# A change to a kernel

A Trainium2 kernel in raw Bass. Each change is traced through the code before it is run; then its result is given, and at the end why.

## The inputs

From the reference program:

~~~python
kernel_name = 'mk_gps_d1_gnn_r8_096f5d'
~~~

The reference program's inputs, by name, type and shape:

~~~text
x: float32 [1250, 512]
src: int32 [40000]
dst: int32 [40000]
L0_gnn_gate_W: float32 [512, 4]
L0_gnn_gate_b: float32 [4]
L0_gnn_Wl: float32 [4, 2, 512, 512]
L0_gnn_bl: float32 [4, 2, 512]
L0_gnn_Wr: float32 [4, 2, 512, 512]
L0_mix_ln1_g: float32 [2, 512]
L0_mix_ln1_b: float32 [2, 512]
L0_mix_ln2_g: float32 [2, 512]
L0_mix_ln2_b: float32 [2, 512]
L0_mix_Wq: float32 [2, 512, 512]
L0_mix_bq: float32 [2, 512]
L0_mix_Wk: float32 [2, 512, 512]
L0_mix_bk: float32 [2, 512]
L0_mix_Wv: float32 [2, 512, 512]
L0_mix_bv: float32 [2, 512]
L0_mix_Wo: float32 [2, 512, 512]
L0_mix_bo: float32 [2, 512]
L0_mix_proj: float32 [2, 256, 64]
L0_mix_W1: float32 [2, 512, 2048]
L0_mix_b1: float32 [2, 2048]
L0_mix_W2: float32 [2, 2048, 512]
L0_mix_b2: float32 [2, 512]
~~~

## The kernel

This version passes the check below. Parts that the changes do not touch are left out, as marked.

~~~python
from contextlib import ExitStack
import numpy as np
import concourse.bass as bass
from concourse import mybir
F32 = mybir.dt.float32
F32R = mybir.dt.float32r
F16 = mybir.dt.float16
BF16 = mybir.dt.bfloat16
I32 = mybir.dt.int32
ACT = mybir.ActivationFunctionType
ALU = mybir.AluOpType
X = mybir.AxisListType.X
MAX_REDUCE = bass.bass_isa.ReduceOp.max
N, D, E = 1250, 512, 40000
T = 10
P = N // T
K = D // 128
CHUNKS = ((0, 500), (500, 500), (1000, 250))
GROUPS3 = ((0, 4), (4, 8), (8, 10))
CE = 125
NC = E // CE
CQ, CR = 4, NC // 4
# ... lines 23 to 26 left out
GW = DG * T
# ... lines 28 to 32 left out
EXPERTS = 4
DEPTH, HEADS, DH, M = 2, 8, 64, 256
PAIRS = HEADS // 2
FF = 2048
FT = FF // 128
NORM = float(DH) ** -0.25
# ... lines 39 to 44 stand in the diff
class OnChip:
    pass
def tile(t):
    return slice(t * P, (t + 1) * P)
def emit_norm_stats(nc, vec, act_done, std_ready, seen, src, st, mv, rstd, std):
    for t in range(T):
        last = nc.vector.bn_stats(st[:, t, :], src[:, t, :])
    vec.drain()
    for t in range(T):
        last = nc.vector.bn_aggr(mv[:, t, :], st[:, t, :])
    last.then_inc(std_ready, 1)
    vec.wait_ge(act_done, seen)
    nc.vector.reciprocal(rstd[:], std[:])
    vec.drain()
def stage_normalise_and_index(nc, m, x, src, dst, xn_dram):
    with ExitStack() as ctx:
        def sb(name, shape, dt=F32):
            return ctx.enter_context(nc.sbuf_tensor(name, shape, dt))
        def sem(name):
            return ctx.enter_context(nc.semaphore(name))
        x_in = nc.alloc_sbuf_tensor_at("x_in", [P, T, D], F32, offset=m.at_parts)
        st = sb("st0", [P, T, 6])
        mv = sb("mv0", [P, T, 2])
        std = sb("std0", [P, T])
        rstd = sb("rstd0", [P, T])
        edge_i = sb("edge_i", [CR, 2, CQ, CE], I32)
        edge_f = sb("edge_f", [CR, 2, CQ, CE])
        src_tile = sb("src_tile", [CR, CQ, CE])
        src_row = sb("src_row", [CR, CQ, CE])
        key = sb("key", [CR, CQ, CE])
# ... lines 75 to 90 left out
        x_loaded = [sem("x_loaded0"), sem("x_loaded1")]
        edges_loaded = sem("edges_loaded")
        consts_made = sem("consts_made")
        ident_cleared = sem("ident_cleared")
        var_ready = sem("var_ready")
        std_made = sem("std_made")
        xn_ready = sem("xn_ready")
        xn_turned = sem("xn_turned")
        xnT_copied = sem("xnT_copied")
        keys_ready = sem("keys_ready")
        keys_turned = sem("keys_turned")
# ... lines 102 to 104 left out
        xv = x.rearrange("(t p) d -> p t d", p=P)
        H = T // 2
# ... lines 107 to 116 stand in the diff
            @block.gpsimd
            def _(pool):
                pool.memset(m.ident[:], 0.0).then_inc(ident_cleared, 1)
                pool.wait_ge(ident_cleared, 1)
                pool.affine_select(out=m.ident[:], in_=m.ident[:], compare_op=ALU.not_equal, fill=1.0,
# ... lines 122 to 124 left out
                pool.iota(step_i[:], pattern=[[0, CQ], [-B, CR // B]], base=-B, channel_multiplier=1).then_inc(consts_made, 1)
# ... lines 126 to 129 left out
                pool.partition_all_reduce(ends_all[:], ends[:], CR, MAX_REDUCE).then_inc(ends_global, 1)
            @block.scalar
            def _(act):
                act.wait_ge(consts_made, 7)
                act.wait_ge(var_ready, 1)
                nc.scalar.activation(std[:], mv[:, :, 1], ACT.Sqrt, bias=m.eps_col[0:P, :]).then_inc(std_made, 1)
                for t in range(T):
                    act.wait_ge(xn_turned, t + 1)
                    nc.scalar.activation(m.xnT[:, :, tile(t)],
                                         m.ps[:, t % 4, 0:D // 128 * P].rearrange("p (k n) -> p k n", k=K),
                                         ACT.Copy).then_inc(xnT_copied, 1)
# ... lines 141 to 152 stand in the diff
                nc.vector.tensor_scalar(src_tile[:], edge_f[:, 0], float(P), None, ALU.is_ge)
                for k in range(2, T):
                    vec.drain()
                    nc.vector.scalar_tensor_tensor(src_tile[:], edge_f[:, 0], float(k * P), src_tile[:], ALU.is_ge, ALU.add)
                vec.drain()
                nc.vector.scalar_tensor_tensor(src_row[:], src_tile[:], -float(P), edge_f[:, 0], ALU.mult, ALU.add)
                nc.vector.scalar_tensor_tensor(key[:], edge_f[:, 1], float(T), src_tile[:], ALU.mult, ALU.add)\
                    .then_inc(keys_ready, 1)
# ... lines 161 to 181 left out
                for n in range(2):
                    nc.vector.tensor_reduce(ends[:, n, :], cand[:, n].rearrange("p q g -> p g q"), X, ALU.max)\
                        .then_inc(ends_local, 1) if n else \
# ... lines 185 to 190 stand in the diff
                nc.vector.tensor_scalar(rng[:, 0], rng[:, 0], float(NB - 1), None, ALU.min)
                vec.drain()
                nc.vector.tensor_tensor(rng[:, 1], ends_all[0:1, 1], rng[:, 0], ALU.subtract)
# ... lines 194 to 210 left out
                vec.wait_ge(keys_turned, 1)
                nc.vector.tensor_copy(m.src_rowT[:], m.ps[0:CE, 4, 0:NC])
                nc.vector.tensor_copy(m.keyT[:], m.ps[0:CE, 5, 0:NC])
# ... lines 214 to 219 stand in the diff
                        pe.wait_ge(xnT_copied, t - 3)
                    for k in range(K):
# ... lines 222 to 232 stand in the diff
        def sb(name, shape, dt):
            return ctx.enter_context(nc.sbuf_tensor(name, shape, dt))
        def sem(name):
            return ctx.enter_context(nc.semaphore(name))
# ... lines 237 to 253 left out
        with nc.Block() as block:
# ... lines 255 to 283 left out
            def _(pe):
                pe.sem_inc(slots_free, SLOTS)
                pe.wait_ge(zeroed, 1)
                with pe.Fori(0, NG // BANKS) as turn:
                    for bank in range(BANKS):
                        g = turn * BANKS + bank
                        acc = m.ps[0:P, bank, 0:GW]
# ... lines 291 to 305 left out
            def _(act):
                act.sem_inc(banks_free, BANKS)
                with act.Fori(0, NC // R // 2) as pair:
                    for half in range(2):
# ... lines 310 to 313 left out
                        nc.scalar.activation(row_hot[:, bass.ds(r * R, R), :], off_squared[:, half], ACT.Relu,
                                             bias=m.ones[0:CE, 0:1], scale=-1.0).then_inc(rows_ready, 1)
                with act.Fori(0, NG // BANKS) as turn:
                    for bank in range(BANKS):
                        g = turn * BANKS + bank
                        act.wait_ge(group_counted, g + 1)
                        act.wait_ge(group_counted, 1)
# ... lines 321 to 327 stand in the diff
        def sem(name):
            return ctx.enter_context(nc.semaphore(name))
        gw = sb("gw", [128, K, EXPERTS])
        gb = sb("gb", [P, EXPERTS])
        lg = sb("lg", [P, T, EXPERTS])
        top = sb("top", [P, T])
        total = sb("total", [P, T])
        gates = sb("gates", [P, EXPERTS, T])
        rank = sb("rank", [P, EXPERTS, T])
# ... lines 337 to 347 stand in the diff
        gate_exp = sem("gate_exp")
# ... lines 349 to 352 left out
        mean_high = sem("mean_high")
# ... lines 354 to 381 stand in the diff
                                last = nc.tensor.matmul(m.ps[0:P, 3, t:t + 1], deg_part[:, tile(t)], m.ones[0:P, 0:1],
                                                        start=True, stop=True)
                            last.then_inc(deg_summed, 1)
                        if n >= RING:
                            pe.wait_ge(mean_ready, n - RING + 1)
# ... lines 387 to 392 left out
            def _(act):
# ... lines 394 to 397 left out
                for n, (f, (c0, cn)) in enumerate(SUMS):
                    act.wait_ge(mean_ready, n + 1)
                    nc.scalar.activation(m.parts[:, MEAN, 0, f, c0:c0 + cn], mean[:, n % 2, 0:cn], ACT.Copy).then_inc(mean_high, 1)
            @block.gpsimd
            def _(pool):
# ... lines 403 to 405 left out
                for n, (f, (c0, cn)) in enumerate(SUMS):
                    pool.wait_ge(mean_high, n + 1)
                    pool.tensor_tensor(m.parts[:, MEAN, 1, f, c0:c0 + cn], mean[:, n % 2, 0:cn],
                                       m.parts[:, MEAN, 0, f, c0:c0 + cn].bitcast(F32), ALU.subtract).then_inc(mean_low, 1)
            @block.vector
            def _(vec):
                nc.vector.tensor_reduce(deg_part[:], m.adjT[:, :, 0:N].rearrange("p s d -> p d s"), X, ALU.add)\
# ... lines 413 to 419 stand in the diff
                vec.drain()
                nc.vector.tensor_tensor(lg[:], lg[:], top[:].unsqueeze(2).to_broadcast([P, T, EXPERTS]), ALU.subtract)\
# ... lines 422 to 435 stand in the diff
                for i, (d0, dn) in enumerate(CHUNKS):
                    nc.vector.tensor_reduce(top_chunk[:, i:i + 1], m.ps[0:1, i, 0:dn], X, ALU.max)
# ... lines 438 to 441 left out
                for n, (f, (c0, cn)) in enumerate(SUMS):
# ... lines 443 to 445 left out
                    nc.vector.tensor_tensor(mean[:, n % 2, 0:cn], m.ps[:, 4 + n % RING, 0:cn], inv_row[:, c0:c0 + cn],
                                            ALU.mult).then_inc(mean_ready, 1)
# ... lines 448 to 455 left out
                for e in range(EXPERTS):
# ... lines 457 to 464 left out
                    nc.vector.scalar_tensor_tensor(m.gate[:, e, :], rank[:, e, :], 1.5, gates[:, e, :], ALU.is_lt, ALU.mult)
def emit_split_product(nc, out, lhs, rhs, first, last):
    lhs_high, lhs_low = lhs
    rhs_high, rhs_low = rhs
# ... lines 469 to 477 stand in the diff
    ORDER = (("first", 0), ("first", 1), ("second", 0), ("first", 2), ("second", 1), ("second", 2))
    with ExitStack() as ctx:
        def sb(name, shape, dt=F32):
            return ctx.enter_context(nc.sbuf_tensor(name, shape, dt))
        def sem(name):
            return ctx.enter_context(nc.semaphore(name))
# ... lines 484 to 486 left out
        bl1 = sb("bl1", [128, EXPERTS * K])
        bl2 = sb("bl2", [P, D])
        BLOCK_BYTES, G_BYTES = K * D * 4, T * D * 4
        at_h = -(-nc.sbuf_base // 64) * 64
# ... lines 491 to 496 stand in the diff
        hT = place("hT", [128, 2, 2, K, CHUNKS[0][1]], F32R, at_h)
        w2 = place("w2", [128, 2, 2, K, D], F32R, at_g)
        w1 = place("w1", [128, 2, 2, K, D], F32R, at_w1)
        landing = place("w_landing", [128, LAND, K, D], F32, at_land)
        adj = place("adj", [P, T, N], F32R, m.at_parts)
        at_acc = m.at_parts + -(-T * N * 4 // 64) * 64
        acc = place("acc", [P, T, D], F32, at_acc)
        g_in = place("g_in", [P, G_RING, D], F32, at_acc + G_BYTES)
        assert at_acc + G_BYTES + G_RING * D * 4 <= m.at_parts + 4 * K * N * 4
# ... lines 506 to 520 stand in the diff
            sem("g_high"), sem("g_low"), sem("out_summed"), sem("out_read"), sem("out_added"), sem("gnn_stored"))
        TILES = [range(*c) for c in GROUPS3]
        with nc.Block() as block:
            @block.sync
            def _(sp):
                def load_block(n):
                    W, layer = (Wl, Wr)[n % 2], n // 2 % 2
                    if n >= LAND:
                        sp.wait_ge(w_split, n - LAND + 1)
                    sp.dma_start(landing[:, n % LAND], W[n // 4, layer].rearrange("(k p) n -> p k n", p=128)).then_inc(landed[n % LAND], 16)
                def store(e, c):
                    for t in TILES[c]:
                        sp.wait_ge(g_staged, e * T + t + 1 + 2)
                        sp.dma_start(g_dram[e, t], staged[:, t % 2, 0]).then_inc(g_stored[t % 2], 16)
                        sp.wait_ge(u_staged, e * T + t + 1 + 2)
                        sp.dma_start(u_dram[e, t], staged[:, t % 2, 1]).then_inc(u_stored[t % 2], 16)
                def load_g(e, t):
                    n = e * T + t
                    if n >= G_RING:
                        sp.wait_ge(g_low, n - G_RING + 1)
                    sp.dma_start(g_in[:, n % G_RING], g_dram[e, t]).then_inc(g_loaded[n % G_RING], 16)
                def load_u(e, t):
                    n = e * T + t
# ... lines 544 to 551 stand in the diff
                load_block(3)
                for e in range(EXPERTS):
                    if e:
                        sp.wait_ge(bl2_used, e)
                    sp.dma_start(bl2[:], bl[e, 1].partition_broadcast(P)).then_inc(bl2_loaded, 16)
# ... lines 557 to 560 left out
                    if e == LAST:
                        sp.wait_ge(h_summed, EXPERTS * HN)
                        sp.dma_start(adj[:].bitcast(F32), adj_dram).then_inc(adj_loaded, 16)
                        for n in range(2):
# ... lines 565 to 571 stand in the diff
                    store(e, 2)
# ... lines 573 to 581 stand in the diff
                            load_g(e + 1, t)
                sp.wait_ge(out_added, EXPERTS * T)
                sp.dma_start(gnn_dram.rearrange("(t p) d -> p t d", p=P), acc[:]).then_inc(gnn_stored, 16)
# ... lines 585 to 646 left out
            def _(act):
                def weight_high(block_n, e):
                    n = block_n % 2
                    act.wait_ge(landed[n], e * 32 + 16 * (block_n // 2 + 1))
                    dst = (w1, w2)[block_n // 2 % 2]
                    nc.scalar.activation(dst[:, n, 0], landing[:, n], ACT.Copy).then_inc(w_high, 1)
                def hidden(e, c):
                    c0, cn = CHUNKS[c]
                    for f in range(K):
                        n = c * K + f
                        act.wait_ge(h_summed, e * HN + (n + 1))
# ... lines 658 to 661 left out
                def stage_g(e, c):
                    for t in TILES[c]:
# ... lines 664 to 669 stand in the diff
                    for layer, c in ORDER:
                        if layer == "first":
# ... lines 672 to 677 stand in the diff
                    act.wait_ge(u_summed, e * T + T)
# ... lines 679 to 682 left out
                weight_high(1, 0)
# ... lines 684 to 696 stand in the diff
                    n = block_n % 2
                    pool.wait_ge(w_high, e * 4 + (block_n + 1))
                    dst = (w1, w2)[block_n // 2 % 2]
                    pool.tensor_tensor(dst[:, n, 1], landing[:, n], dst[:, n, 0].bitcast(F32), ALU.subtract).then_inc(w_split, 1)
                def expert(e, last):
                    weight_low(2, e)
                    weight_low(3, e)
                    for c, (c0, cn) in enumerate(CHUNKS):
                        for f in range(K):
                            n = c * K + f
                            pool.wait_ge(h_high, e * HN + (n + 1))
                            pool.tensor_tensor(hT[:, c % 2, 1, f, 0:cn], tmp[:, n % 2, 0:cn], hT[:, c % 2, 0, f, 0:cn].bitcast(F32),
                                               ALU.subtract).then_inc(h_low, 1)
# ... lines 710 to 725 left out
            def _(vec):
# ... lines 727 to 731 left out
                with vec.Fori(0, EXPERTS) as e:
                    for layer, c in ORDER:
# ... lines 734 to 739 left out
                        else:
                            if c == 0:
                                vec.wait_ge(bl2_loaded, e * 16 + 16)
                            for t in TILES[c]:
                                vec.wait_ge(u_summed, e * T + (t + 1))
                                vec.wait_ge(u_stored[t % 2], e * (16 * T // 2) + 16 * (t // 2 + 1))
                                nc.vector.tensor_tensor(staged[:, t % 2, 1], m.ps[0:P, 4 + t % 2 * 2 + 1, :], bl2[:], ALU.add)\
# ... lines 747 to 754 stand in the diff
                        vec.wait_ge(out_summed, n + 1)
                        vec.wait_ge(u_loaded[n % U_RING], 16 * (n // U_RING + 1))
                        nc.vector.scalar_tensor_tensor(o[:, t % 2, :], m.ps[0:P, t % 2, :], m.inv_col[:, t:t + 1], u_in[:, n % U_RING],
                                                       ALU.mult, ALU.add).then_inc(out_read, 1)
                        vec.drain()
# ... lines 760 to 766 stand in the diff
    W1 = [4 + 2 * b for b in range(QUARTERS)]
    W2 = [5 + 2 * b for b in range(QUARTERS)]
    SLOT = [0, 1, 0, 1] + [0, 1, 2, 3] * (QUARTERS // 2)
    VW = DH + 1
    OUT_TILES = 512 // (2 * VW)
    CW = 6 * K + FT
    xm = m.xm
    with ExitStack() as ctx:
        def sb(name, shape, dt=F32):
            return ctx.enter_context(nc.sbuf_tensor(name, shape, dt))
        def sem(name):
            return ctx.enter_context(nc.semaphore(name))
# ... lines 779 to 792 left out
        st = sb("st1", [P, T, 6])
        mv = sb("mv1", [P, T, 2])
        std = sb("std1", [P, T])
        rstd = sb("rstd1", [P, T])
# ... lines 797 to 804 left out
        eps_feature = sb("eps_feature", [128, 1])
# ... lines 806 to 818 stand in the diff
        kp = place("kp", [P, 2, T, D], F32, at_kp)
        landing = place("landing", [128, K, D], F32, at_kp + 2 * SLOT_BYTES)
        v = place("v", [P, T, HEADS, VW], F32, at_v)
        o = place("o", [P, T, D], F32, at_o)
        z = o
# ... lines 824 to 830 stand in the diff
        var_ready, std_made, z_ready, y_turned = sem("var_ready1"), sem("std_made1"), sem("z_ready"), sem("y_turned")
# ... lines 832 to 841 left out
        wo_summed, wo_added, h_summed, ff_summed, ff_added = (
# ... lines 843 to 847 left out
        HQ = K * len(CHUNKS)
# ... lines 849 to 856 left out
        assert sorted(t for tiles in FEATURES_AT for t in tiles) == list(range(T)) and len(FEATURES_AT) == T + 2
        OUT_GROUPS = [(t, min(t + OUT_TILES, T)) for t in range(0, T, OUT_TILES)]
        NOG = PAIRS * len(OUT_GROUPS)
# ... lines 860 to 866 stand in the diff
                for i in range(DEPTH):
                    blocks = [w[a][i] for a in ("Wq", "Wk", "Wv", "Wo")]
                    for b in range(QUARTERS):
                        blocks += [w["W1"][i, :, b * D:(b + 1) * D], w["W2"][i, b * D:(b + 1) * D, :]]
                    for n, a in enumerate(blocks):
# ... lines 872 to 875 left out
                        sp.dma_start(landing[:], a.rearrange("(k p) n -> p k n", p=128)).then_inc(w_landed, 16)
                        if n == WQ:
# ... lines 878 to 880 left out
                            for c in range(2):
                                sp.dma_start(proj[:, :, c, :], pv).then_inc(proj_loaded, 16)
                            if i:
# ... lines 884 to 889 stand in the diff
                    return slots[SLOT[n]]
                def turn_rows(i, half):
                    for n, (k, (t0, t1)) in enumerate(TURNS):
# ... lines 893 to 1139 left out
            def _(vec):
# ... lines 1141 to 1145 left out
                    last = nc.vector.memset(halves[h * DH:(h + 1) * DH, h:h + 1], 0.5)
                last.then_inc(halves_ready, 1)
# ... lines 1148 to 1154 stand in the diff
                        nc.vector.bn_stats(st[:, t, :], xm[:, t, :])
                    vec.drain()
                    for t in range(t0, t1):
                        last = nc.vector.bn_aggr(mv[:, t, :], st[:, t, :])
                    last.then_inc(var_ready, 1)
                    vec.wait_ge(std_made, i * 6 + (half * 3 + g + 1))
                    nc.vector.reciprocal(rstd[:, t0:t1], std[:, t0:t1])
                    vec.drain()
                    for t in range(t0, t1):
                        nc.vector.tensor_scalar(z[:, t, :], xm[:, t, :], mv[:, t, 0:1], rstd[:, t:t + 1],
                                                ALU.subtract, ALU.mult).then_inc(z_ready, 1)
# ... lines 1166 to 1168 left out
                with vec.Fori(0, DEPTH) as i:
# ... lines 1170 to 1194 left out
                    for b in ATTENTION:
                        jk, jf = keys_of(b), features_of(b)
                        for s in range(T + 2):
# ... lines 1198 to 1216 left out
                            if b >= 0 and 0 <= t < T and (t % OUT_TILES == OUT_TILES - 1 or t == T - 1):
# ... lines 1218 to 1220 left out
                                ov = m.ps[0:P, 4 + group % 2, 0:n * 2 * VW].rearrange("p (t h c) -> p t h c", h=2, c=VW)
# ... lines 1222 to 1246 left out
                    for b in range(QUARTERS):
# ... lines 1248 to 1250 left out
                        for t in range(T):
                            vec.wait_ge(ff_summed, i * FT_ALL + (b * T + t + 1))
                            nc.vector.tensor_tensor(xm[:, t, :], xm[:, t, :], m.ps[0:P, t % 2, :], ALU.add).then_inc(ff_added, 1)
                        vec.drain()
            @block.gpsimd
            def _(pool):
                def weight_low(i, n):
                    pool.wait_ge(w_high, i * BLOCKS + n + 1)
                    pool.tensor_tensor(slots[SLOT[n]][:, 1], landing[:], slots[SLOT[n]][:, 0].bitcast(F32), ALU.subtract).then_inc(w_split, 1)
# ... lines 1260 to 1266 stand in the diff
                        split_low(i, n, yT[:, 1, k, t0 * P:t1 * P], yT[:, 0, k, t0 * P:t1 * P], (t1 - t0) * P)
                    weight_low(i, WK)
                    pool.wait_ge(rows_loaded, i * 48 + 48)
                    for t in range(T):
                        pool.tensor_tensor(xm[:, t, :], xm[:, t, :], rows[:, 1, :], ALU.add).then_inc(bo_added, 1)
# ... lines 1272 to 1286 left out
                    for t in range(T):
                        pool.tensor_tensor(xm[:, t, :], xm[:, t, :], rows[:, 2, :], ALU.add).then_inc(b2_added, 1)
                    for b in range(QUARTERS):
                        for c, (c0, cn) in enumerate(CHUNKS):
                            for f in range(K):
                                split_low(i, 2 * G + b * HQ + c * K + f, hT[:, 1, f, c0:c0 + cn], hT[:, 0, f, c0:c0 + cn], cn)
                            if c == 0:
# ... lines 1294 to 1309 stand in the diff
        rstd = sb("rstd2", [P, T])
        count_i = sb("count_i", [P, 2, DIGITS], I32)
        down = sb("down", [P, DIGITS])
        up = sb("up", [P, DIGITS])
# ... lines 1314 to 1324 left out
        result_i = sb("result_i", [P, T], I32)
        nibble_i = sb("nibble_i", [P, 2, T], I32)
# ... lines 1327 to 1351 stand in the diff
                nc.scalar.activation(std[:], mv[:, :, 1], ACT.Sqrt, bias=m.eps_col[0:P, :]).then_inc(std_made, 1)
            @block.vector
            def _(vec):
                v = nc.vector
# ... lines 1356 to 1372 stand in the diff
                for n, c in enumerate((MARK, SHL, SHR)):
                    v.tensor_scalar(flag[:, n, :], ln[:, :, c], 0.5, None, ALU.is_gt)
# ... lines 1375 to 1417 left out
                for a in range(2):
                    v.tensor_tensor(hot[:, :, a, :], hot[:, :, a, :], amp[:].unsqueeze(2).to_broadcast([P, T, DIGITS]), ALU.mult)
                vec.drain()
# ... lines 1421 to 1428 stand in the diff
    g_dram = nc.dram_tensor("g_dram", [EXPERTS, T, P, D], F32, kind="Internal").ap()
    u_dram = nc.dram_tensor("u_dram", [EXPERTS, T, P, D], F32, kind="Internal").ap()
    gnn_dram = nc.dram_tensor("gnn_dram", [N, D], F32, kind="Internal").ap()
    with ExitStack() as ctx:
        ctx.enter_context(nc.allow_non_contiguous_dma(reason="bias vectors, one feature per partition"))
        def sb(name, shape, dt=F32):
            return ctx.enter_context(nc.sbuf_tensor(name, shape, dt))
        m = OnChip()
        m.ps = ctx.enter_context(nc.psum_tensor("ps", [128, 8, 512], F32))
        m.ident = sb("ident", [128, 128])
        m.ones = sb("ones", [128, 128])
        m.eps_col = sb("eps_col", [128, 1])
# ... lines 1441 to 1446 stand in the diff
            m.at_parts = -(-nc.sbuf_base // 32) * 32
            m.parts = gsb("parts", [128, 2, 2, K, N], F32R)
            with ExitStack() as counting:
                def csb(name, shape, dt=F32):
                    return counting.enter_context(nc.sbuf_tensor(name, shape, dt))
                m.adjT = csb("adjT", [P, T, N])
                m.xnT = csb("xnT", [128, K, N])
                m.xn = csb("xn", [P, T, D])
                m.src_rowT = csb("src_rowT", [CE, NC])
                m.keyT = csb("keyT", [CE, NC])
                m.shift = csb("shift", [P, NG])
                m.hot = csb("hot", [P, GW], F16)
# ... lines 1459 to 1470 stand in the diff
def kernel(**inputs):
# ... lines 1472 to 1483 left out
~~~

## The check

Each version is built for the chip and then run in the instruction-level simulator with its race detector on. The run must end, and the outputs must be finite and agree with the reference within bounds. A version can fail by a data race, a semaphore race, a deadlock, NaN or inf, wrong values, a read of memory that it has not written, or a refusal by the build. The simulator fills memory that was never written with NaN and refuses most reads of bytes that still belong to an earlier tile.

## Change 1, to the kernel above

~~~diff
--- before.py
+++ after.py
@@ -39,6 +39,7 @@
 FEATURE_EPS = 1e-4
 LN_EPS = 1e-5
 XN, MEAN = 0, 1
+LAND = 2
 EXACT_COUNTS = 1 << 12
 FC, FCN = 5, 250
 FCT = FCN // P
@@ -107,10 +108,10 @@
         with nc.Block() as block:
             @block.sync
             def _(sp):
+                for n, a in enumerate((src, dst)):
+                    sp.dma_start(edge_i[:, n], a.rearrange("(q r e) -> r q e", q=CQ, e=CE)).then_inc(edges_loaded, 16)
                 for h in range(2):
                     sp.dma_start(x_in[:, h * H:(h + 1) * H, :], xv[:, h * H:(h + 1) * H, :]).then_inc(x_loaded[h], 16)
-                for n, a in enumerate((src, dst)):
-                    sp.dma_start(edge_i[:, n], a.rearrange("(q r e) -> r q e", q=CQ, e=CE)).then_inc(edges_loaded, 16)
                 sp.wait_ge(xn_ready, T)
                 sp.dma_start(xn_dram.rearrange("(t p) d -> p t d", p=P), m.xn[:]).then_inc(xn_stored, 16)
                 sp.wait_ge(xn_stored, 16)
@@ -141,12 +142,6 @@
             @block.vector
             def _(vec):
                 vec.wait_ge(consts_made, 7)
-                for h in range(2):
-                    vec.wait_ge(x_loaded[h], 16)
-                emit_norm_stats(nc, vec, std_made, var_ready, 1, x_in, st, mv, rstd, std)
-                for t in range(T):
-                    nc.vector.tensor_scalar(m.xn[:, t, :], x_in[:, t, :], mv[:, t, 0:1], rstd[:, t:t + 1],
-                                            ALU.subtract, ALU.mult).then_inc(xn_ready, 1)
                 vec.wait_ge(edges_loaded, 32)
                 nc.vector.tensor_copy(edge_f[:], edge_i[:])
                 vec.drain()
@@ -185,6 +180,12 @@
                         nc.vector.tensor_reduce(ends[:, n, :], cand[:, n].rearrange("p q g -> p g q"), X, ALU.max)
                 nc.vector.tensor_copy(m.shift[:], shift_i[:])
                 nc.vector.tensor_copy(m.hot[:], hot_i[:])
+                for h in range(2):
+                    vec.wait_ge(x_loaded[h], 16)
+                emit_norm_stats(nc, vec, std_made, var_ready, 1, x_in, st, mv, rstd, std)
+                for t in range(T):
+                    nc.vector.tensor_scalar(m.xn[:, t, :], x_in[:, t, :], mv[:, t, 0:1], rstd[:, t:t + 1],
+                                            ALU.subtract, ALU.mult).then_inc(xn_ready, 1)
                 vec.wait_ge(ends_global, 1)
                 nc.vector.tensor_scalar(rng[:, 0], ends_all[0:1, 0], -1.0, float(NB), ALU.mult, ALU.add)
                 vec.drain()
@@ -214,6 +215,11 @@
             @block.tensor
             def _(pe):
                 pe.wait_ge(consts_made, 7)
+                pe.wait_ge(keys_ready, 1)
+                for n, a in enumerate((src_row, key)):
+                    for q in range(CQ):
+                        last = nc.tensor.transpose(m.ps[0:CE, 4 + n, q * CR:(q + 1) * CR], a[:, q, :], m.ident[0:CR, 0:CR])
+                last.then_inc(keys_turned, 1)
                 for t in range(T):
                     pe.wait_ge(xn_ready, t + 1)
                     if t >= 4:
@@ -222,11 +228,6 @@
                         last = nc.tensor.transpose(m.ps[:, t % 4, k * P:(k + 1) * P], m.xn[:, t, k * 128:(k + 1) * 128],
                                                    m.ident[0:P, 0:P])
                     last.then_inc(xn_turned, 1)
-                pe.wait_ge(keys_ready, 1)
-                for n, a in enumerate((src_row, key)):
-                    for q in range(CQ):
-                        last = nc.tensor.transpose(m.ps[0:CE, 4 + n, q * CR:(q + 1) * CR], a[:, q, :], m.ident[0:CR, 0:CR])
-                last.then_inc(keys_turned, 1)
 def stage_count_edges(nc, m):
     LO, STEPS = (1 << LO_BITS) - 1, (1 << STEPS_BITS) - 1
     with ExitStack() as ctx:
@@ -321,7 +322,7 @@
                         nc.scalar.activation(m.adjT[:, :, bass.ds(g * DG, DG)],
                                              m.ps[0:P, bank, 0:GW].rearrange("p (d s) -> p s d", s=T),
                                              ACT.Copy).then_inc(banks_free, 1)
-def stage_gates_and_first_sum(nc, m, gate_W, gate_b, adj_dram):
+def stage_gates_and_first_sum(nc, m, gate_W, gate_b, adj_dram, Wl, Wr):
     with ExitStack() as ctx:
         def sb(name, shape, dt=F32):
             return ctx.enter_context(nc.sbuf_tensor(name, shape, dt))
@@ -337,11 +338,12 @@
         beats = sb("beats", [P, EXPERTS, T])
         deg_part = sb("deg_part", [P, N])
         inv_row = sb("inv_row", [128, N])
-        inv_tmp = sb("inv_tmp", [128, N])
         inv_ctmp = sb("inv_ctmp", [P, T])
         mean = sb("mean", [128, 2, CHUNKS[0][1]])
+        landing = nc.alloc_sbuf_tensor_at("first_landing", [128, LAND, K, D], F32, offset=m.at_landing)
         top_chunk = sb("top_chunk", [1, len(CHUNKS)])
         top_all = sb("top_all", [1, 1])
+        assert nc.sbuf_base <= m.at_landing
         gate_loaded = sem("gate_loaded")
         gate_summed = sem("gate_summed")
         gate_shifted = sem("gate_shifted")
@@ -354,28 +356,32 @@
         mean_low = sem("mean_low")
         xn_high = sem("xn_high")
         adj_stored = sem("adj_stored")
+        GATES_AT = 64
         SUMS = [(f, chunk) for f in range(K) for chunk in CHUNKS]
-        RING = 3
+        RING = 4
         with nc.Block() as block:
             @block.sync
             def _(sp):
                 sp.dma_start(gw[:], gate_W.rearrange("(k p) e -> p k e", p=128)).then_inc(gate_loaded, 16)
                 sp.dma_start(gb[:], gate_b.partition_broadcast(P)).then_inc(gate_loaded, 16)
                 sp.dma_start(adj_dram, m.adjT[:]).then_inc(adj_stored, 16)
+                for n, W in enumerate((Wl, Wr)):
+                    sp.dma_start(landing[:, n], W[0, 0].rearrange("(k p) n -> p k n", p=128)).then_inc(m.landed[n], 16)
                 sp.wait_ge(adj_stored, 16)
             @block.tensor
             def _(pe):
                 pe.wait_ge(gate_loaded, 32)
                 for t in range(T):
                     for k in range(K):
-                        last = nc.tensor.matmul(m.ps[0:P, 7, t * EXPERTS:(t + 1) * EXPERTS], m.xnT[:, k, tile(t)], gw[:, k, :],
+                        last = nc.tensor.matmul(m.ps[0:P, 3, GATES_AT + t * EXPERTS:GATES_AT + (t + 1) * EXPERTS], m.xnT[:, k, tile(t)], gw[:, k, :],
                                                 start=(k == 0), stop=(k == K - 1))
                 last.then_inc(gate_summed, 1)
                 n = 0
                 for f in range(K):
                     for c0, cn in CHUNKS:
-                        if n == 3:
+                        if n == RING:
                             pe.wait_ge(deg_part_ready, 1)
+                            pe.wait_ge(gate_shifted, 1)
                             for i, (d0, dn) in enumerate(CHUNKS):
                                 nc.tensor.matmul(m.ps[:, i, 0:dn], m.ones[0:P, :], deg_part[:, d0:d0 + dn], start=True, stop=True)
                             for t in range(T):
@@ -413,7 +419,7 @@
                     .then_inc(deg_part_ready, 1)
                 vec.wait_ge(gate_loaded, 32)
                 vec.wait_ge(gate_summed, 1)
-                nc.vector.tensor_tensor(lg[:], m.ps[0:P, 7, 0:T * EXPERTS].rearrange("p (t e) -> p t e", e=EXPERTS),
+                nc.vector.tensor_tensor(lg[:], m.ps[0:P, 3, GATES_AT:GATES_AT + T * EXPERTS].rearrange("p (t e) -> p t e", e=EXPERTS),
                                         gb[:].unsqueeze(1).to_broadcast([P, T, EXPERTS]), ALU.add)
                 vec.drain()
                 nc.vector.tensor_reduce(top[:], lg[:], X, ALU.max)
@@ -422,14 +428,14 @@
                     .then_inc(gate_shifted, 1)
                 vec.wait_ge(deg_summed, 1)
                 for i, (d0, dn) in enumerate(CHUNKS):
-                    nc.vector.tensor_scalar(inv_tmp[:, d0:d0 + dn], m.ps[:, i, 0:dn], 1.0, None, ALU.max)
+                    nc.vector.tensor_scalar(inv_row[:, d0:d0 + dn], m.ps[:, i, 0:dn], 1.0, None, ALU.max)
                 nc.vector.tensor_scalar(inv_ctmp[:], m.ps[0:P, 3, 0:T], 1.0, None, ALU.max)
                 vec.drain()
-                nc.vector.reciprocal(inv_tmp[:], inv_tmp[:])
+                nc.vector.reciprocal(inv_row[:], inv_row[:])
                 nc.vector.reciprocal(inv_ctmp[:], inv_ctmp[:])
                 vec.drain()
                 for i, (d0, dn) in enumerate(CHUNKS):
-                    nc.vector.scalar_tensor_tensor(inv_row[:, d0:d0 + dn], m.ps[:, i, 0:dn], 0.0, inv_tmp[:, d0:d0 + dn],
+                    nc.vector.scalar_tensor_tensor(inv_row[:, d0:d0 + dn], m.ps[:, i, 0:dn], 0.0, inv_row[:, d0:d0 + dn],
                                                    ALU.is_gt, ALU.mult)
                 nc.vector.scalar_tensor_tensor(m.inv_col[:], m.ps[0:P, 3, 0:T], 0.0, inv_ctmp[:], ALU.is_gt, ALU.mult)
                 vec.drain()
@@ -469,9 +475,8 @@
     nc.tensor.matmul(out, lhs_high, rhs_high, start=first, stop=False)
     nc.tensor.matmul(out, lhs_high, rhs_low, start=False, stop=False)
     return nc.tensor.matmul(out, lhs_low, rhs_high, start=False, stop=last)
-def stage_experts(nc, m, Wl, bl, Wr, adj_dram, g_dram, u_dram, gnn_dram):
-    LAND = 2
-    G_RING = U_RING = 4
+def stage_experts(nc, m, x, Wl, bl, Wr, xn_dram, adj_dram, g_dram, u_dram, gnn_dram):
+    G_RING, U_RING = 4, 3
     NC3 = len(CHUNKS)
     HN = K * NC3
     LAST = EXPERTS - 1
@@ -491,6 +496,10 @@
         at_g = at_h + 2 * 2 * K * CHUNKS[0][1] * 4
         at_w1 = at_g + 4 * BLOCK_BYTES
         at_land = at_w1 + 4 * BLOCK_BYTES
+        assert at_land <= m.at_landing
+        at_land = m.at_landing
+        at_w1 = at_land - 4 * BLOCK_BYTES
+        at_g = at_w1 - 4 * BLOCK_BYTES
         assert at_g + 4 * G_BYTES <= at_land + LAND * BLOCK_BYTES and 2 * G_BYTES >= 4 * BLOCK_BYTES
         def place(name, shape, dt, offset):
             return nc.alloc_sbuf_tensor_at(name, shape, dt, offset=offset)
@@ -506,15 +515,18 @@
         g = [place(f"g{n}", [P, 2, T, D], F32R, at_g + (1 - n) * 2 * G_BYTES) for n in range(2)]
         u_in = place("u_in", [P, U_RING, D], F32, at_h)
         o = place("o_gnn", [P, 2, D], F32, at_h + U_RING * D * 4)
+        m.at_xm = at_h + (U_RING + 2) * D * 4
+        m.xm = place("xm", [P, T, D], F32, m.at_xm)
+        assert m.at_xm + T * D * 4 <= at_g
         bl1_loaded, bl1_turned, bl1_ready, bl2_loaded, bl2_used = (
             sem("bl1_loaded"), sem("bl1_turned"), sem("bl1_ready"), sem("bl2_loaded"), sem("bl2_used"))
-        landed = [sem("landed0"), sem("landed1")]
+        landed = m.landed
         w_high, w_split = sem("e_high"), sem("e_split")
         h_summed, h_exact, h_high, h_low = sem("h_summed"), sem("h_exact_ready"), sem("h_high"), sem("h_low")
         g_summed, g_staged, u_summed, u_staged = sem("g_summed"), sem("g_staged"), sem("u_summed"), sem("u_staged")
         g_stored = [sem("g_stored0"), sem("g_stored1")]
         u_stored = [sem("u_stored0"), sem("u_stored1")]
-        adj_loaded = sem("adj_loaded")
+        adj_loaded, x_loaded = sem("adj_loaded"), sem("x_loaded")
         g_loaded = [sem(f"g_loaded{n}") for n in range(G_RING)]
         u_loaded = [sem(f"u_loaded{n}") for n in range(U_RING)]
         g_high, g_low, out_summed, out_read, out_added, gnn_stored = (
@@ -544,8 +556,6 @@
                     if n >= U_RING:
                         sp.wait_ge(out_added, n - U_RING + 1)
                     sp.dma_start(u_in[:, n % U_RING], u_dram[e, t]).then_inc(u_loaded[n % U_RING], 16)
-                load_block(0)
-                load_block(1)
                 for e in range(EXPERTS):
                     sp.dma_start(bl1_rows[e * K:(e + 1) * K, :], bl[e, 0].rearrange("(k p) -> k p", p=128)).then_inc(bl1_loaded, 16)
                 load_block(2)
@@ -565,7 +575,11 @@
                             sp.wait_ge(g_stored[n], 16 * (T // 2) + 16)
                         for t in range(G_RING):
                             load_g(0, t)
+                        sp.dma_start(acc[:], x.rearrange("(t p) d -> p t d", p=P)).then_inc(x_loaded, 16)
                     store(e, 1)
+                    if e == LAST:
+                        for t in range(G_RING, T):
+                            load_g(0, t)
                     if e < LAST:
                         load_block(4 * e + 6)
                         load_block(4 * e + 7)
@@ -573,9 +587,9 @@
                 for n in range(2):
                     sp.wait_ge(g_stored[n], 16 * (EXPERTS * T // 2) + 16)
                     sp.wait_ge(u_stored[n], 16 * (EXPERTS * T // 2) + 16)
-                for t in range(G_RING, T):
-                    load_g(0, t)
                 for e in range(EXPERTS):
+                    if e == 1:
+                        sp.dma_start(m.xm[:], xn_dram.rearrange("(t p) d -> p t d", p=P)).then_inc(m.xm_loaded, 16)
                     for t in range(T):
                         load_u(e, t)
                         if e < LAST:
@@ -664,6 +678,10 @@
                         act.wait_ge(g_summed, e * T + (t + 1))
                         act.wait_ge(g_stored[t % 2], e * (16 * T // 2) + 16 * (t // 2 + 1))
                         nc.scalar.activation(staged[:, t % 2, 0], m.ps[0:P, 4 + t % 2 * 2, :], ACT.Copy).then_inc(g_staged, 1)
+                def split_g(e, t):
+                    n = e * T + t
+                    act.wait_ge(g_loaded[n % G_RING], 16 * (n // G_RING + 1))
+                    nc.scalar.activation(g[e % 2][:, 0, t, :], g_in[:, n % G_RING], ACT.Copy).then_inc(g_high, 1)
                 def expert(e, last):
                     weight_high(2, e)
                     weight_high(3, e)
@@ -672,6 +690,9 @@
                             hidden(e, c)
                         else:
                             stage_g(e, c)
+                            if last and c == 1:
+                                for t in range(T):
+                                    split_g(0, t)
                         if (layer, c) == ("first", 2) and not last:
                             weight_high(4, e)
                             weight_high(5, e)
@@ -684,13 +705,11 @@
                 with act.Fori(0, LAST) as e:
                     expert(e, False)
                 expert(LAST, True)
-                for e in range(EXPERTS):
+                for e in range(1, EXPERTS):
                     if e >= 2:
                         act.wait_ge(out_summed, (e - 1) * T)
                     for t in range(T):
-                        n = e * T + t
-                        act.wait_ge(g_loaded[n % G_RING], 16 * (n // G_RING + 1))
-                        nc.scalar.activation(g[e % 2][:, 0, t, :], g_in[:, n % G_RING], ACT.Copy).then_inc(g_high, 1)
+                        split_g(e, t)
             @block.gpsimd
             def _(pool):
                 def weight_low(block_n, e):
@@ -747,8 +766,7 @@
                                     .then_inc(u_staged, 1)
                     vec.drain().then_inc(bl2_used, 1)
                 vec.sem_inc(out_read, 2)
-                nc.vector.memset(acc[:], 0.0)
-                vec.drain()
+                vec.wait_ge(x_loaded, 16)
                 for e in range(EXPERTS):
                     for t in range(T):
                         n = e * T + t
@@ -760,7 +778,7 @@
                         nc.vector.tensor_scalar(o[:, t % 2, :], o[:, t % 2, :], 0.0, m.gate[:, e, t:t + 1], ALU.max, ALU.mult)
                         vec.drain()
                         nc.vector.tensor_tensor(acc[:, t, :], acc[:, t, :], o[:, t % 2, :], ALU.add).then_inc(out_added, 1)
-def stage_mixer(nc, m, w, xn_dram):
+def stage_mixer(nc, m, w, gnn_dram):
     WQ, WK, WV, WO = range(4)
     QUARTERS = FF // D
     BLOCKS = 4 + 2 * QUARTERS
@@ -806,13 +824,15 @@
         SLOT_BYTES, KP_BYTES, V_BYTES = 2 * K * D * 4, T * D * 4, T * HEADS * VW * 4
         at_y = -(-nc.sbuf_base // 64) * 64
         at_qk = at_y + 2 * K * N * 4
-        at_kp = at_qk + 2 * K * N * 4
-        at_v = at_kp + 2 * KP_BYTES
+        at_v = m.at_xm + T * D * 4
         at_o = at_v + V_BYTES
+        at_kp = at_o + KP_BYTES
+        assert at_qk + 2 * K * N * 4 <= m.at_xm and at_kp + 2 * KP_BYTES <= nc.sbuf_top
         assert 2 * SLOT_BYTES + K * D * 4 <= 2 * KP_BYTES and 2 * SLOT_BYTES <= V_BYTES + KP_BYTES and SLOT_BYTES <= V_BYTES
         def place(name, shape, dt, offset):
             return nc.alloc_sbuf_tensor_at(name, shape, dt, offset=offset)
         yT = place("yT", [128, 2, K, N], F32R, at_y)
+        m.gnn = place("gnn", [P, T, D], F32, at_y)
         qT = place("qT", [128, K, N], F32, at_qk)
         kT = place("kT", [128, K, N], F32, at_qk + K * N * 4)
         hT = place("hidT", [128, 2, K, N], F32R, at_qk)
@@ -824,7 +844,7 @@
         squares = [place(f"squares{n}", [128, N], F32, at_o + n * (T * D * 4 // PAIRS // 32 * 32)) for n in range(PAIRS)]
         assert T * D * 4 // PAIRS // 32 * 32 >= N * 4
         slots = [place(f"wslot{n}", [128, 2, K, D], F32R, (at_kp if n < 2 else at_v) + n % 2 * SLOT_BYTES) for n in range(4)]
-        x_loaded, cols_loaded, rows_loaded, proj_loaded = sem("xm_loaded"), sem("cols_loaded"), sem("rows_loaded"), sem("proj_loaded")
+        cols_loaded, rows_loaded, proj_loaded = sem("cols_loaded"), sem("rows_loaded"), sem("proj_loaded")
         w_landed, w_high, w_split = sem("w_landed"), sem("w_high"), sem("w_split")
         cols_turned, layer_cols_ready = sem("cols_turned"), sem("layer_cols_ready")
         proj_turned, projT_ready, halves_ready = sem("proj_turned"), sem("projT_ready"), sem("halves_ready")
@@ -860,7 +880,6 @@
         with nc.Block() as block:
             @block.sync
             def _(sp):
-                sp.dma_start(xm[:], xn_dram.rearrange("(t p) d -> p t d", p=P)).then_inc(x_loaded, 16)
                 for n, a in enumerate(("ln1_g", "ln1_b", "ln2_g", "ln2_b", "bq", "bk")):
                     sp.dma_start(col_rows[n * DEPTH * K:(n + 1) * DEPTH * K, :], w[a].rearrange("l (k p) -> (l k) p", p=128)).then_inc(cols_loaded, 16)
                 sp.dma_start(col_rows[6 * DEPTH * K:, :], w["b1"].rearrange("l (f p) -> (l f) p", p=128)).then_inc(cols_loaded, 16)
@@ -884,6 +903,8 @@
                                 sp.wait_ge(b2_added, i * T)
                             for j, r in enumerate(("bv", "bo", "b2")):
                                 sp.dma_start(rows[:, j], w[r][i].partition_broadcast(P)).then_inc(rows_loaded, 16)
+                sp.wait_ge(h_summed, DEPTH * QUARTERS * HQ)
+                sp.dma_start(m.gnn[:], gnn_dram.rearrange("(t p) d -> p t d", p=P)).then_inc(m.gnn_loaded, 16)
             @block.tensor
             def _(pe):
                 def parts(n):
@@ -1148,7 +1169,7 @@
                 vec.wait_ge(cols_turned, 1)
                 nc.vector.tensor_copy(all_cols[:], m.ps[:, 6, 0:DEPTH * CW])
                 vec.drain()
-                vec.wait_ge(x_loaded, 16)
+                vec.wait_ge(m.xm_loaded, 16)
                 def norm_group(i, half, g):
                     t0, t1 = GROUPS3[g]
                     for t in range(t0, t1):
@@ -1260,7 +1281,7 @@
                 def split_low(i, n, dst, high, width):
                     pool.wait_ge(high_ready, i * SPLITS + n + 1)
                     pool.tensor_tensor(dst, tmp[:, n % 2, 0:width], high.bitcast(F32), ALU.subtract).then_inc(low_ready, 1)
-                pool.wait_ge(x_loaded, 16)
+                pool.wait_ge(m.xm_loaded, 16)
                 for i in range(DEPTH):
                     weight_low(i, WQ)
                     for n, (k, (t0, t1)) in enumerate(TURNS):
@@ -1294,16 +1315,16 @@
                                 weight_low(i, W2[b])
                             if c == 2 and b + 1 < QUARTERS:
                                 weight_low(i, W1[b + 1])
-def stage_shift_unit(nc, m, x, gnn_dram, out):
+def stage_shift_unit(nc, m, out):
     MARK, SHL, SHR, LO, DIGITS, OUT = 0, 39, 40, 64, 16, 128
+    WIDE = OUT + 2 * DIGITS
     with ExitStack() as ctx:
         def sb(name, shape, dt=F32):
             return ctx.enter_context(nc.sbuf_tensor(name, shape, dt))
         def sem(name):
             return ctx.enter_context(nc.semaphore(name))
-        y = sb("y", [P, T, D])
-        gnn = sb("gnn", [P, T, D])
-        ln = sb("ln", [P, T, D])
+        y = m.xm
+        ln = nc.alloc_sbuf_tensor_at("ln", [P, T, D], F32, offset=m.at_xm + T * D * 4)
         st = sb("st2", [P, T, 6])
         mv = sb("mv2", [P, T, 2])
         std = sb("std2", [P, T])
@@ -1327,25 +1348,27 @@
         nibble = sb("nibble", [P, 2, T])
         amp = sb("amp", [P, T])
         hot = sb("hot2", [P, T, 2, DIGITS])
-        x_loaded, gnn_loaded = sem("y_loaded"), sem("gnn_loaded")
         counts_made, var_ready, std_made = sem("counts_made"), sem("var_ready2"), sem("std_made2")
-        out_ready, out_stored = sem("out_ready"), sem("out_stored")
-        xv = x.rearrange("(t p) d -> p t d", p=P)
+        ln_ready, wide_ready, narrow_ready, out_stored = (
+            sem("ln_ready"), sem("wide_ready"), sem("narrow_ready"), sem("out_stored"))
         ov = out.rearrange("(t p) d -> p t d", p=P)
         with nc.Block() as block:
             @block.sync
             def _(sp):
-                sp.dma_start(y[:], xv).then_inc(x_loaded, 16)
-                sp.dma_start(gnn[:], gnn_dram.rearrange("(t p) d -> p t d", p=P)).then_inc(gnn_loaded, 16)
                 for h in range(2):
                     a, b = h * T // 2, (h + 1) * T // 2
-                    sp.wait_ge(out_ready, b)
-                    sp.dma_start(ov[:, a:b, :], ln[:, a:b, :]).then_inc(out_stored, 16)
-                sp.wait_ge(out_stored, 32)
+                    sp.wait_ge(wide_ready, b)
+                    sp.dma_start(ov[:, a:b, WIDE:], ln[:, a:b, WIDE:]).then_inc(out_stored, 16)
+                sp.wait_ge(narrow_ready, 1)
+                sp.dma_start(ov[:, :, 0:WIDE], ln[:, :, 0:WIDE]).then_inc(out_stored, 16)
+                sp.wait_ge(out_stored, 48)
             @block.gpsimd
             def _(pool):
                 pool.iota(count_i[:, 0], pattern=[[-1, DIGITS]], base=DIGITS, channel_multiplier=0).then_inc(counts_made, 1)
                 pool.iota(count_i[:, 1], pattern=[[1, DIGITS]], base=0, channel_multiplier=0).then_inc(counts_made, 1)
+                for t in range(T):
+                    pool.wait_ge(ln_ready, t + 1)
+                    pool.tensor_tensor(ln[:, t, WIDE:], ln[:, t, WIDE:], y[:, t, WIDE:], ALU.add).then_inc(wide_ready, 1)
             @block.scalar
             def _(act):
                 act.wait_ge(var_ready, 1)
@@ -1356,17 +1379,13 @@
                 vec.wait_ge(counts_made, 2)
                 v.tensor_copy(down[:], count_i[:, 0])
                 v.tensor_copy(up[:], count_i[:, 1])
-                vec.wait_ge(x_loaded, 16)
-                vec.wait_ge(gnn_loaded, 16)
+                vec.wait_ge(m.gnn_loaded, 16)
                 for t in range(T):
-                    v.tensor_tensor(y[:, t, :], y[:, t, :], gnn[:, t, :], ALU.add)
-                vec.drain()
-                for t in range(T):
-                    v.tensor_tensor(y[:, t, :], y[:, t, :], m.xm[:, t, :], ALU.add)
+                    v.tensor_tensor(y[:, t, :], y[:, t, :], m.gnn[:, t, :], ALU.add)
                 vec.drain()
                 emit_norm_stats(nc, vec, std_made, var_ready, 1, y, st, mv, rstd, std)
                 for t in range(T):
-                    v.tensor_scalar(ln[:, t, :], y[:, t, :], mv[:, t, 0:1], rstd[:, t:t + 1], ALU.subtract, ALU.mult)
+                    v.tensor_scalar(ln[:, t, :], y[:, t, :], mv[:, t, 0:1], rstd[:, t:t + 1], ALU.subtract, ALU.mult).then_inc(ln_ready, 1)
                 vec.drain()
                 v.scalar_tensor_tensor(first[:].rearrange("p t a d -> p t (a d)"), ln[:, :, LO:LO + 3 * DIGITS], 0.5,
                                        ln[:, :, LO:LO + 3 * DIGITS], ALU.is_gt, ALU.bypass)
@@ -1421,8 +1440,7 @@
                 v.tensor_tensor(ln[:, :, OUT:OUT + 2 * DIGITS], ln[:, :, OUT:OUT + 2 * DIGITS],
                                 hot[:].rearrange("p t a d -> p t (a d)"), ALU.add)
                 vec.drain()
-                for t in range(T):
-                    v.tensor_tensor(ln[:, t, :], ln[:, t, :], y[:, t, :], ALU.add).then_inc(out_ready, 1)
+                v.tensor_tensor(ln[:, :, 0:WIDE], ln[:, :, 0:WIDE], y[:, :, 0:WIDE], ALU.add).then_inc(narrow_ready, 1)
 def gps_block(nc, a, out):
     xn_dram = nc.dram_tensor("xn_dram", [N, D], F32, kind="Internal").ap()
     adj_dram = nc.dram_tensor("adj_dram", [P, T, N], F32, kind="Internal").ap()
@@ -1441,6 +1459,10 @@
         m.inv_col = sb("inv_col", [P, T])
         m.gate = sb("gate", [P, EXPERTS, T])
         m.top_degree = sb("top_degree", [1, 1], I32)
+        m.landed = [ctx.enter_context(nc.semaphore(f"landed{n}")) for n in range(LAND)]
+        m.gnn_loaded = ctx.enter_context(nc.semaphore("gnn_loaded"))
+        m.xm_loaded = ctx.enter_context(nc.semaphore("xm_loaded"))
+        m.at_landing = nc.sbuf_top // 32 * 32 - LAND * K * D * 4
         with ExitStack() as graph:
             def gsb(name, shape, dt=F32):
                 return graph.enter_context(nc.sbuf_tensor(name, shape, dt))
@@ -1459,12 +1481,11 @@
                 m.ranges = csb("ranges", [1, NG], I32)
                 stage_normalise_and_index(nc, m, a["x"], a["src"], a["dst"], xn_dram)
                 stage_count_edges(nc, m)
-                stage_gates_and_first_sum(nc, m, a["L0_gnn_gate_W"], a["L0_gnn_gate_b"], adj_dram)
+                stage_gates_and_first_sum(nc, m, a["L0_gnn_gate_W"], a["L0_gnn_gate_b"], adj_dram, a["L0_gnn_Wl"], a["L0_gnn_Wr"])
             nc.disable_value_cache = True
-            stage_experts(nc, m, a["L0_gnn_Wl"], a["L0_gnn_bl"], a["L0_gnn_Wr"], adj_dram, g_dram, u_dram, gnn_dram)
-        m.xm = sb("xm", [P, T, D])
-        stage_mixer(nc, m, {k[len("L0_mix_"):]: v for k, v in a.items() if k.startswith("L0_mix_")}, xn_dram)
-        stage_shift_unit(nc, m, a["x"], gnn_dram, out)
+            stage_experts(nc, m, a["x"], a["L0_gnn_Wl"], a["L0_gnn_bl"], a["L0_gnn_Wr"], xn_dram, adj_dram, g_dram, u_dram, gnn_dram)
+        stage_mixer(nc, m, {k[len("L0_mix_"):]: v for k, v in a.items() if k.startswith("L0_mix_")}, gnn_dram)
+        stage_shift_unit(nc, m, out)
 _INS = ["x", "src", "dst", "L0_gnn_gate_W", "L0_gnn_gate_b", "L0_gnn_Wl", "L0_gnn_bl", "L0_gnn_Wr", "L0_mix_ln1_g", "L0_mix_ln1_b",
         "L0_mix_ln2_g", "L0_mix_ln2_b", "L0_mix_Wq", "L0_mix_bq", "L0_mix_Wk", "L0_mix_bk", "L0_mix_Wv", "L0_mix_bv",
         "L0_mix_Wo", "L0_mix_bo", "L0_mix_proj", "L0_mix_W1", "L0_mix_b1", "L0_mix_W2", "L0_mix_b2"]
~~~

### Trace

1. Hunks in order.
 - `LAND` becomes global.
 - Index stage: SP loads edges before `x_in`; DVE normalises after the `m.shift`/`m.hot` copies; PE turns keys (banks 4, 5) before the xn tiles (banks 0 to 3).
 - Gates stage: logits move from bank 7 to bank 3, columns 64 to 103; `RING` is 4; `inv_row` absorbs `inv_tmp`; two weight blocks land at `m.at_landing`.
 - Experts: new offsets, `U_RING` 3, `m.xm` inside the old hT range, `acc` loaded from x, `split_g(0, t)` and `load_g(0, 4..9)` earlier.
 - Mixer: xm is preplaced, v/o/kp are reordered, `m.gnn` lands over yT.
 - Shift unit: y is `m.xm`, `ln` is placed after it, Pool adds columns from 160 up, and there are three stores.
 - Top level: outer semaphores and new arguments.

2. Index stage order. DVE waits `edges_loaded` 32, makes `key` and increments `keys_ready`. PE waits for that and then transposes into banks 4 and 5. DVE reads those only after `keys_turned`. Could the swap make a cycle? DVE reaches `emit_norm_stats` with no wait on PE; ACT needs `var_ready` 1 from DVE and returns `std_made`. PE tile t=0 needs `xn_ready` 1, and t=4 needs `xnT_copied` 1, which ACT gives after `xn_turned` 1. Pool's all-reduce waits on the range ends, produced before the norm. No cycle. The `x_in` bytes at `m.at_parts` are read under `x_loaded` 16 for both halves.

3. Bank 3 in the gates stage. Logit group t writes columns 64+4t to 67+4t, so 64 to 103. The groups run one after another, so each `start` clears bits of finished groups only. DVE reads bank 3 after `gate_summed`, and PE meanwhile writes banks 4 to 7 (n=0 to 3). At n=4 PE waits `deg_part_ready` and `gate_shifted` before `m.ps[0:P, 3, t:t + 1]`. `gate_shifted` follows a drain after the `lg` read, so no bank conflict arises. At n=4 it then waits `mean_ready` 1, at n=11 it waits 8. DVE needs `deg_summed`, which is issued before that wait: no deadlock.

4. In-place `inv_row`. The max is written, drained, inverted in place, drained, then masked chunk by chunk at identical start and extent. Each chunk touches only its own columns, so the values equal the old ones.

5. Early landing. The first writes are `m.landed[0]` += 16 and `m.landed[1]` += 16. `assert nc.sbuf_base <= m.at_landing` keeps live tensors of that stage below. Experts places `landing` at the same `m.at_landing`, with the same shape; block n sits at n·8192 in both. ACT's `weight_high(0, 0)` waits `landed[0]` 16. Block 2 waits `w_split` 1 before overwriting, and the semaphores are outer, so no count restarts. The differing tensor name is only an address alias.

6. Experts layout. BLOCK_BYTES is 8192 and G_BYTES 20480. Relative to `at_g`: w2 is 0 to 32768, w1 32768 to 65536, landing 65536 to 81920. g[1] is 0 to 40960, g[0] 40960 to 81920. hT is 32000 bytes from `at_h`; the assertion `at_land <= m.at_landing` keeps it below `at_g`. u_in takes 6144, o takes 4096, xm 10240 to 30720: inside hT.

7. Can early `split_g(0, t)` overwrite live weights? `g[0]` overlaps w1 and landing, never w2. ACT has passed `g_summed` 38 in `stage_g(3, 1)`. PE order puts ("first", 2) before ("second", 1), so all w1 reads are complete. The last landing blocks were consumed before w2 was usable. That closes it. g[1] does overlap w2; its first tile n=10 waits `g_loaded[2]` 48, and SP issues that load after waiting for every g and u store.

8. Does moving `load_g(0, 4..9)` before `store(e, 2)` deadlock? SP waits `g_low` 1 to 6. ACT splits tiles 0 to 3 from loads already issued, and Pool lowers them once its hT work is finished, which `hidden(3, 2)` already fed. SP then issues tile 4, and ACT waits `g_loaded[0]` 32. Before that, `store(3, 1)` needs u_staged through tile 7, which PE and DVE reach without the splits. Tile 9 needs `g_low` 6, already supplied. Pool's g loop lies in left-out lines. The reads of `g_dram[0]` are covered by `g_stored` 96, which is five stores plus the initial 16.

9. `acc` and `m.xm` loads. `acc` lies in parts, whose readers end at `h_summed` EXPERTS·HN, waited earlier by SP; DVE waits `x_loaded` 16. xm is issued at e=1, after all g and u stores, so hT is dead. `U_RING` 3: n=3 waits `out_added` 1, n=39 waits 37, which is tile 36, the previous holder of slot 0. The result is x plus the expert sum, matching the dropped x addition later.

10. Mixer layout. V_BYTES is 20800, KP_BYTES 20480. Slots 2 and 3 need 32768 of v+o's 41280; slots 0 and 1 plus landing need 40960, equal to 2·KP_BYTES. The top needs at_h + 10240 + 20480 + 20800 + 20480 + 40960 = at_h + 112960. Experts already guarantees at_h + 113920 within the top, so 960 bytes remain. The lower assertion, yT and qk below `at_xm`, depends on left-out sizes; the total cannot be formed.

11. `m.gnn` over yT. SP waits `h_summed` 2·4·12 = 96, the last hidden product. That is the last visible use of yT; the second MLP product uses hidT and weights. The Pool low parts precede PE's reads. The `gnn_stored` wait falls in left-out lines. DVE and Pool wait `m.xm_loaded` before touching xm.

12. Shift unit. Could its sb tensors hit gnn? Before `gnn_loaded` only the small `count_i`, `down` and `up` are written, near the base and beneath the mixer's rows and scratch. After the additions gnn is dead. Pool tile t waits `ln_ready` t+1 and uses columns 160 to 511; visible DVE work after the normalising uses columns 0 to 159. These are disjoint. Wide stores wait 5 and 10, the narrow store waits `narrow_ready` 1, and the sum 48 matches three DMAs. Pool's operands are all SBUF, hence legal.

13. Weighing: no printed line shows a fault. The riskiest new access is ACT writing g[0] over w1 during the last expert, closed by `act.wait_ge(g_summed, e * T + (t + 1))` with PE's order. Remaining doubt sits in the unseen Pool g loop and in the mixer space assertion. A pass is the forecast.

Verdict before the run: it passes the check (chance of passing: 82 in 100).

### Result

The version read memory that it had not written, or went out of bounds.

~~~text
RuntimeError: Attempt to read data for sbuf tensor w_landing_1604 (id: 76) accessed memory that's potentially conflicting with
  - first_landing_1212 (line 343, 
~~~

## Trying a fix

The message, cut inside its second line, refuses a read through `w_landing` (id 76) because those bytes conflict with `first_landing`, allocated at line 343. Change 1 makes the gates stage load `Wl` and `Wr` through `first_landing`, and drops `load_block(0)` and `load_block(1)`. The experts stage then places a second tensor, `w_landing`, at the same `m.at_landing`. ACT's first reads, likely `weight_high(0, 0)`, pass their `m.landed` wait, but `w_landing` has not written bytes 0 to 16383 of that range; they still belong to `first_landing`. Step 5 dismissed the name as an alias. One handle must serve both the early loads and their readers. Carrying it on `m` keeps the early landing; reloading would undo it. `m.xm` and `m.gnn` already cross stages on one handle.

~~~diff
--- before.py
+++ after.py
@@ -341,5 +341,5 @@
         inv_ctmp = sb("inv_ctmp", [P, T])
         mean = sb("mean", [128, 2, CHUNKS[0][1]])
-        landing = nc.alloc_sbuf_tensor_at("first_landing", [128, LAND, K, D], F32, offset=m.at_landing)
+        landing = m.landing = nc.alloc_sbuf_tensor_at("first_landing", [128, LAND, K, D], F32, offset=m.at_landing)
         top_chunk = sb("top_chunk", [1, len(CHUNKS)])
         top_all = sb("top_all", [1, 1])
@@ -507,5 +507,5 @@
         w2 = place("w2", [128, 2, 2, K, D], F32R, at_g)
         w1 = place("w1", [128, 2, 2, K, D], F32R, at_w1)
-        landing = place("w_landing", [128, LAND, K, D], F32, at_land)
+        landing = m.landing
         adj = place("adj", [P, T, N], F32R, m.at_parts)
         at_acc = m.at_parts + -(-T * N * 4 // 64) * 64
~~~

Blocks 0 and 1 are now written and read through one tensor, and later `load_block` calls write that same tensor. Offset, shape and dtype are unchanged, so no space total or semaphore count moves, and `at_land` still feeds its assertion. The later `g[0]` overlap writes before its own reads. The remaining risk is a second fault behind this early stop, in the experts' tail, the mixer's reused ranges or the shift unit; the printed waits cover those. Chance of passing: 85 in 100.

The patched version passed the check.

The run confirms that one tensor for the early loads and their readers satisfies the simulator, and that no further fault shows behind the first stop. The try said that the printed waits cover the later stages, but Pool's g loop and the wait on `gnn_stored` lie in left-out lines, so for those only the passing run speaks. The patched version was not run on a chip. The patch moves no data and adds no wait: the program does the same as before, and the check is quiet because the handle is shared. It gives up nothing of the early landing. Passing the tensor as a stage argument would serve as well.

## Why change 1 failed

The deciding rule is in the stated check, borne out by both runs: most reads of bytes that still belong to an earlier tile are refused, and equal offset, shape and dtype do not transfer them to a second tensor. Before the change, the loads and their readers shared one tensor inside the experts stage.

From the code this failure is checker only: `weight_high` waits on `landed[n]` for 16, which the Trainium skill's DMA page says means all the data has landed.

The trace in hindsight. Step 5 compared offset, shape and semaphore counts, and assumed that the checker follows bytes alone. The question that decides the case is who writes blocks 0 and 1 through the experts' own tensor before `nc.scalar.activation(dst[:, n, 0], landing[:, n], ACT.Copy)`. Once `load_block(0)` and `load_block(1)` are gone, the answer is no one.

Step 13 then held that no printed line shows a fault, which is false for this check: the two placements at `m.at_landing` and the removed `load_block` calls are printed. It named the g[0] overlay as the riskiest access, though that overlay writes through its own tensor before reading. The recounted figures hold: `g_summed` 38, `g_loaded[2]` 48, `g_stored` 96, the wait of 37 on `out_added`, and the 960-byte margin. The patched version treats the landing as the change already treats `m.xm` and `m.gnn`.

To carry over. When a load moves into an earlier stage while its reader stays in a later one, check that both use the same allocated tensor, since equal offset and shape did not satisfy this simulator. A handle carried across the stages did.
